# Graph attention networks over 64 graphs, with layer norms

A Trainium2 kernel in raw Bass, and a series of changes to it. Each change is traced through the code, then its result is given.

The kernel handles 64 graphs of 128 nodes in 16 groups of four, and keeps all node features on chip in `xs`. `first_network` runs 48 software-pipelined steps (three layers of attention, layer norm and a GELU feed-forward part), and `other_networks` then pipelines three stages over the 16 groups. The tensor engine fills PSUM banks with matmuls and transposes, the scalar engine does copies, `Exp`, `Gelu` and `Relu`, the vector engine does scores, norms and residuals, and gpsimd does the `pow` roots. Each of these engines has its own unrolled head, `Fori` loop and tail. Explicit semaphores with counts computed from the step index order the engines and guard the reuse of single-slot buffers such as `stage`, `v`, `r3` and the PSUM banks.

## The inputs

The reference program's inputs, by name, type and shape:

~~~text
x: float32 [64, 128, 256]
adj: int32 [64, 128, 128]
L0_gnn_attn_w: float32 [3, 512]
L0_gnn_attn_b: float32 [3]
L0_gnn_W1: float32 [3, 256, 1024]
L0_gnn_b1: float32 [3, 1024]
L0_gnn_W2: float32 [3, 1024, 256]
L0_gnn_b2: float32 [3, 256]
L0_gnn_g1: float32 [3, 256]
L0_gnn_beta1: float32 [3, 256]
L0_gnn_g2: float32 [3, 256]
L0_gnn_beta2: float32 [3, 256]
L1_gnn_W: float32 [256, 256]
L1_gnn_a: float32 [512, 1]
L2_gnn_weights: float32 [2, 256, 256]
L2_gnn_bias: float32 [16, 256]
L3_gnn_W: float32 [256, 256]
L3_gnn_b: float32 [256]
L3_gnn_attn: float32 [256, 256]
~~~

## The kernel

This version passes the check below. Parts that the changes do not touch are left out, as marked.

~~~python
import concourse.bass as bass
from concourse import mybir
from contextlib import ExitStack
F32, F16, BF16, I32 = mybir.dt.float32, mybir.dt.float16, mybir.dt.bfloat16, mybir.dt.int32
ALU, ACT, AX = mybir.AluOpType, mybir.ActivationFunctionType, mybir.AxisListType
B, N, D = 64, 128, 256
G = 4
NG = B // G
T = G * N
L = 3
KD = D // 128
H = 4 * D
KH = H // 128
STEPS = L * NG
EPS = 1e-5
SLOPE = 0.2
FAR = 9e15
WS = 64.0
HB = 3
PT_AT = 2
AGG_AT = 6
def first_network(nc, xs, ident, half, bank, x, adj, attn_w, attn_b, w1, b1_down, w2, b2, g1, beta1, g2, beta2, g1_down, beta1_down):
    ctx = ExitStack()
    with ctx:
        def sb(name, shape, dt=F32):
            return ctx.enter_context(nc.sbuf_tensor(name, shape, dt))
        def sem(name):
            return ctx.enter_context(nc.semaphore(name))
# ... lines 29 to 71 left out
        def pair(banks, g):
            return banks[g // 2][:, (g % 2) * D:(g % 2 + 1) * D]
# ... lines 74 to 118 left out
            def load_w(l):
                eng.dma_start(stage[:, 0:2048].rearrange("p (k h) -> p k h", k=KD),
                              w1[l].rearrange("(k p) h -> p k h", p=128)).then_inc(w_in[0], 16)
                eng.dma_start(stage[:, 2048:4096].rearrange("p (k d) -> p k d", k=KH),
                              w2[l].rearrange("(k p) d -> p k d", p=128)).then_inc(w_in[1], 16)
            def load_adj(g, b):
                eng.dma_start(adji[:, b, :, :], adj[g].rearrange("g i j -> i g j")).then_inc(adj_in[b], 16)
            def load_x(g, b):
                eng.dma_start(xs[:, g, :, :], x[g].rearrange("g n d -> n g d")).then_inc(x_in[b], 16)
# ... lines 128 to 163 left out
            def wide(t, l):
                return t[:, l, :].unsqueeze(1).to_broadcast([128, G, D])
            def root(var_ready, rstd_ready, ve, rstd, s):
                eng.wait_ge(var_ready, s + 1)
                eng.tensor_tensor(out=rstd[:, :], in0=ve[:, :], in1=half[:, :], op=ALU.pow).then_inc(rstd_ready, 1)
# ... lines 169 to 184 left out
            def step(t, first=False, last=False):
                if not first:
                    u = t - 1
                    root(var2_ready, rstd2_ready, ve2, rstd2, u)
                    gain2(u, u & (NG - 1), layer(u))
                if not last:
                    s = t + 1
                    root(var1_ready, rstd1_ready, ve1, rstd1, s)
                    gain1(s, layer(s))
# ... lines 194 to 200 left out
        def _(eng):
# ... lines 202 to 210 left out
            def exps(s):
                eng.wait_ge(scores_ready, s + 1)
                for g in range(G):
                    ins = eng.activation(v[:, g, :], v[:, g, :], ACT.Exp, bias=nm[:, g:g + 1],
                                         accum_out=rs[:, g:g + 1])
                ins.then_inc(exp_done, 1)
            def heads(s):
                for k in range(KD):
                    eng.wait_ge(ht_ready, KD * s + k + 1)
                    eng.activation(ht[:, 0, k, :], agg[k][:, :], ACT.Copy).then_inc(hth_done, 1)
            def pt_copy(s):
                eng.wait_ge(pt_ready, s + 1)
                eng.activation(pts[:, :, :].rearrange("p g n -> p (g n)"), sp[:, :], ACT.Copy).then_inc(pt_copied, 1)
            def gelus(t, l, first=False, more=1):
                if not first:
                    eng.wait_ge(ff_ready, G * t)
                for m in range(KH):
                    eng.wait_ge(hid_ready, KH * t + m + 1)
                    if not (first and m < HB):
                        eng.wait_ge(gl_done, KH * t + reuse(m))
                    eng.activation(g32[:, m % HB, :], hid[m % HB][:, :], ACT.Gelu, scale=1.0 / WS,
                                   bias=b1c[:, l, m:m + 1]).then_inc(gelu_done, 1)
                    eng.wait_ge(gelu_done, KH * t + m + 1)
                    eng.activation(gt[:, 0, m, :], g32[:, m % HB, :], ACT.Copy).then_inc(gh_done, 1)
                    if m == PT_AT and more:
# ... lines 236 to 252 left out
        def _(eng):
            def spread(s):
                eng.wait_ge(cols_done, 2 * G * (s + 1))
                for g in range(G):
                    ins = eng.matmul(sp[:, g * N:(g + 1) * N], sij[:, G + g:G + g + 1].to_broadcast([128, 128]),
                                     ident[:, :], start=True, stop=True)
                ins.then_inc(spread_ready, 1)
            def turn(s):
                eng.wait_ge(exp_done, s + 1)
                for g in range(G):
                    ins = eng.transpose(sp[:, g * N:(g + 1) * N], v[:, g, :], ident[:, :])
                ins.then_inc(pt_ready, 1)
            def gather(s, slot, first=False):
                eng.wait_ge(pt_copied, s + 1)
                eng.wait_ge(x_ready, s + 1)
                if not first:
                    eng.wait_ge(htl_done, KD * s)
                for g in range(G):
                    eng.matmul(pair(agg, g), pts[:, g, :], xs[:, slot, g, :], start=True, stop=True)\
                       .then_inc(agg_ready, 1)
            def shift(l):
                eng.wait_ge(w_in[0], 16 * (l + 1))
                for m in range(KH):
                    for k in range(KD):
                        ins = eng.matmul(ff[0][:, KH * l + m:KH * l + m + 1], stage[:, H * k + 128 * m:H * k + 128 * (m + 1)],
                                         beta1c[:, l, k:k + 1], start=(k == 0), stop=(k == KD - 1))
                ins.then_inc(shift_ready, 1)
            def heads(s):
                eng.wait_ge(z_ready, s + 1)
                for k in range(KD):
                    for g in range(G):
                        ins = eng.transpose(agg[k][:, g * N:(g + 1) * N], z[:, g, k * 128:(k + 1) * 128], ident[:, :])
                    ins.then_inc(ht_ready, 1)
            def up(t, l, first, more):
                for m in range(KH):
                    if m == 0:
                        eng.wait_ge(htl_done, KD * (t + 1))
                    if not (first and m < HB):
                        eng.wait_ge(gelu_done, KH * t + reuse(m))
                    n = 0
                    for k in range(KD):
                        for w, a in ((w1h, 0), (w1h, 1), (w1l, 0)):
                            ins = eng.matmul(hid[m % HB][:, :], w[:, l, k, m * 128:(m + 1) * 128], ht[:, a, k, :],
                                             start=(n == 0), stop=(n == 3 * KD - 1))
                            n += 1
                    ins.then_inc(hid_ready, 1)
                    if m == PT_AT and more >= 1:
                        turn(t + 1)
                    if m == AGG_AT and more >= 1:
                        gather(t + 1, (t + 1) & (NG - 1))
            def down(t, l, g, first=False):
                if g == 0:
                    eng.wait_ge(b1_ready, L) if first else eng.wait_ge(z2_ready, t)
                for k in range(KH):
                    eng.wait_ge(gh_done, KH * t + k + 1) if g == 0 else None
                    eng.wait_ge(gl_done, KH * t + k + 1) if g == 0 else None
                    for a, w in ((0, w2h), (0, w2l), (1, w2h)):
                        ins = eng.matmul(pair(ff, g), gt[:, a, k, g * N:(g + 1) * N], w[:, l, k, :],
                                         start=(k == 0 and a == 0 and w is w2h), stop=(k == KH - 1 and a == 1))
                ins.then_inc(ff_ready, 1)
            eng.wait_ge(const_ready, 2)
            eng.wait_ge(par_in, 16 * 10)
            for l in range(L):
                shift(l)
            spread(0)
            turn(0)
            gather(0, 0, first=True)
            heads(0)
            spread(1)
            def step(t, l, first=False, more=2):
                up(t, l, first, more)
                for g in range(G):
                    down(t, l, g, first)
                    if g == 1 and more >= 2:
                        spread(t + 2)
                    if g == G - 2 and more >= 1:
                        heads(t + 1)
            eng.wait_ge(w_used, (KD + 1) * L)
            eng.wait_ge(w_split, (KD + 1) * L)
            step(0, 0, first=True)
            with eng.Fori(1, STEPS - 2) as t:
                step(t, layer(t))
# ... lines 335 to 337 left out
        def _(eng):
            def low_halves(l):
                for k in range(KD):
                    eng.wait_ge(w_used, (KD + 1) * l + k + 1)
                    eng.scalar_tensor_tensor(out=w1l[:, l, k, :], in0=stage[:, H * k:H * (k + 1)],
                                             scalar=g1c[:, l, k:k + 1], in1=w1h[:, l, k, :],
                                             op0=ALU.mult, op1=ALU.subtract).then_inc(w_split, 1)
                eng.wait_ge(w_used, (KD + 1) * (l + 1))
                eng.scalar_tensor_tensor(out=w2l[:, l, :, :].rearrange("p k h -> p (k h)"),
                                         in0=stage[:, KD * H:2 * KD * H], scalar=WS,
                                         in1=w2h[:, l, :, :].rearrange("p k h -> p (k h)"),
                                         op0=ALU.mult, op1=ALU.subtract).then_inc(w_split, 1)
            def shift(l):
                eng.wait_ge(shift_ready, l + 1)
                eng.tensor_tensor(out=b1c[:, l, :], in0=b1c[:, l, :], in1=ff[0][:, KH * l:KH * (l + 1)], op=ALU.add)\
                   .then_inc(b1_ready, 1)
# ... lines 354 to 358 left out
            for g in range(NG):
                eng.wait_ge(adj_in[g % 2], 16 * (g // 2 + 1))
                if g:
                    eng.wait_ge(init_chain, g + 1)
                eng.scalar_tensor_tensor(out=edge, in0=adji[:, g % 2, :, :], scalar=0.0,
                                         in1=ident[:, :].unsqueeze(1).to_broadcast([128, G, N]),
                                         op0=ALU.is_gt, op1=ALU.max).then_inc(adj_used, 1)
                eng.wait_ge(adj_used, g + 1)
                eng.tensor_scalar(mask[:, g, :, :], edge, 1.0, FAR, ALU.subtract, ALU.mult).then_inc(init_chain, 1)
            for l in range(1, L):
                low_halves(l)
            eng.wait_ge(init_chain, NG + 1)
            def cols(s, slot, l, graphs=range(G), first=False):
                eng.wait_ge(x_ready, s + 1)
                for g in graphs:
                    for a in range(2):
                        if not first or g:
                            eng.wait_ge(cols_done, 2 * G * s + 2 * g + a - 1)
                        ins = eng.scalar_tensor_tensor(out=junk[:, a, :], in0=xs[:, slot, g, :], scalar=1.0,
                                                       in1=aw[:, l, a * D:(a + 1) * D], op0=ALU.mult, op1=ALU.mult,
                                                       accum_out=sij[:, a * G + g:a * G + g + 1])
                        ins.then_inc(cols_done, 1)
            def scores(s, l):
                eng.wait_ge(cols_done, 2 * G * (s + 1))
                eng.wait_ge(spread_ready, s + 1)
                eng.scalar_tensor_tensor(out=v[:, :, :], in0=sp[:, :].rearrange("p (g n) -> p g n", g=G),
                                         scalar=ab[:, l:l + 1] if isinstance(l, int) else ab[:, bass.ds(l, 1)],
                                         in1=sij[:, 0:G].unsqueeze(2).to_broadcast([128, G, N]),
                                         op0=ALU.add, op1=ALU.add).then_inc(score_chain, 1)
            def scores_end(s, slot):
                eng.wait_ge(score_chain, 3 * s + 1)
                eng.scalar_tensor_tensor(out=v[:, :, :], in0=v[:, :, :], scalar=SLOPE, in1=v[:, :, :],
                                         op0=ALU.mult, op1=ALU.max).then_inc(score_chain, 1)
                eng.wait_ge(score_chain, 3 * s + 2)
                eng.tensor_tensor(out=v[:, :, :], in0=v[:, :, :], in1=mask[:, slot, :, :], op=ALU.add)\
                   .then_inc(score_chain, 1)
                eng.wait_ge(score_chain, 3 * s + 3)
                eng.tensor_reduce(nm[:, :], v[:, :, :], AX.X, ALU.max, negate=True).then_inc(scores_ready, 1)
            def recip(s):
                eng.wait_ge(exp_done, s + 1)
                eng.reciprocal(rinv[:, :], rs[:, :]).then_inc(rinv_ready, 1)
            def moments(zt, st, mv, ve, chain, base, var_ready):
# ... lines 401 to 410 left out
                eng.tensor_scalar(ve[:, G - 1:G], mv[:, G - 1:G, 1], EPS, None, ALU.add).then_inc(var_ready, 1)
            def gathered(s, slot, first=False):
                if not first:
                    eng.wait_ge(hb_ready, s)
                    eng.wait_ge(ht_ready, KD * s)
                eng.wait_ge(rinv_ready, s + 1)
                for g in range(G):
                    eng.wait_ge(agg_ready, G * s + g // 2 * 2 + 2)
                    eng.scalar_tensor_tensor(out=z[:, g, :], in0=pair(agg, g), scalar=rinv[:, g:g + 1],
                                             in1=xs[:, slot, g, :], op0=ALU.mult, op1=ALU.add).then_inc(ln1_chain, 1)
            def norm1(s):
                moments(z, st1, mv1, ve1, ln1_chain, (2 * G + 2) * s, var1_ready)
            def norm1_end(s):
                eng.wait_ge(rstd1_ready, s + 1)
                for g in range(G):
                    ins = eng.tensor_scalar(z[:, g, :], z[:, g, :], mv1[:, g, 0:1], rstd1[:, g:g + 1],
                                            ALU.subtract, ALU.mult)
                ins.then_inc(z_ready, 1)
            def head_low(s):
                for k in range(KD):
                    eng.wait_ge(hth_done, KD * s + k + 1)
                    eng.tensor_tensor(out=ht[:, 1, k, :], in0=agg[k][:, :], in1=ht[:, 0, k, :], op=ALU.subtract)\
                       .then_inc(htl_done, 1)
            def gelu_low(t, m):
                eng.wait_ge(gh_done, KH * t + m + 1)
                eng.tensor_tensor(out=gt[:, 1, m, :], in0=g32[:, m % HB, :], in1=gt[:, 0, m, :], op=ALU.subtract)\
                   .then_inc(gl_done, 1)
            def residual2(t, i, first=False):
                if i == 0:
                    eng.wait_ge(hb_ready, t + 1)
                    if not first:
                        eng.wait_ge(x_stored, t)
                eng.wait_ge(ff_ready, G * t + 2 * i + 2)
                eng.scalar_tensor_tensor(out=z2[:, 2 * i:2 * i + 2, :].rearrange("p g d -> p (g d)"),
                                         in0=ff[i][:, :], scalar=1.0 / WS,
                                         in1=hb[:, t & 1, 2 * i:2 * i + 2, :].rearrange("p g d -> p (g d)"),
                                         op0=ALU.mult, op1=ALU.add).then_inc(ln2_chain, 2)
            def norm2(t):
                moments(z2, st2, mv2, ve2, ln2_chain, (2 * G + 2) * t, var2_ready)
            def norm2_end(t):
                eng.wait_ge(rstd2_ready, t + 1)
                for g in range(G):
                    ins = eng.tensor_scalar(z2[:, g, :], z2[:, g, :], mv2[:, g, 0:1], rstd2[:, g:g + 1],
                                            ALU.subtract, ALU.mult)
                ins.then_inc(z2_ready, 1)
            cols(0, 0, 0, first=True)
            scores(0, 0)
            scores_end(0, 0)
            recip(0)
            gathered(0, 0, first=True)
            norm1(0)
            norm1_end(0)
            head_low(0)
            cols(1, 1, 0)
            scores(1, 0)
            scores_end(1, 1)
            for l in range(L):
                shift(l)
            def step(t, first=False, more=2):
                if not first:
                    residual2(t - 1, 1)
                    norm2(t - 1)
                gelu_low(t, 0)
                gelu_low(t, 1)
                if not first:
                    norm2_end(t - 1)
                for m in range(2, KH):
                    gelu_low(t, m)
                    if m >= KH - 1 - G and m < KH - 1 and more >= 2:
                        cols(t + 2, (t + 2) & (NG - 1), layer(t + 2), [m - (KH - 1 - G)])
                if more >= 1:
                    recip(t + 1)
                    gathered(t + 1, (t + 1) & (NG - 1))
                    norm1(t + 1)
                if more >= 2:
                    scores(t + 2, layer(t + 2))
                if more >= 1:
                    norm1_end(t + 1)
                if more >= 2:
                    scores_end(t + 2, (t + 2) & (NG - 1))
                if more >= 1:
                    head_low(t + 1)
                residual2(t, 0, first)
            step(0, first=True)
            with eng.Fori(1, STEPS - 2) as t:
                step(t)
            step(STEPS - 2, more=1)
            step(STEPS - 1, more=0)
            residual2(STEPS - 1, 1)
            norm2(STEPS - 1)
            norm2_end(STEPS - 1)
def wait(eng, sem, value):
    if not isinstance(value, int) or value > 0:
        eng.wait_ge(sem, value)
def other_networks(nc, xs, ident, half, bank, x, adj, w1g, a1g, w2g, bias, w3, b3_down, b3, attn3, out):
    ctx = ExitStack()
    with ctx:
        def sb(name, shape, dt=F32):
            return ctx.enter_context(nc.sbuf_tensor(name, shape, dt))
        sems = {}
        def sem(name):
            sems[name] = ctx.enter_context(nc.semaphore(name))
            return sems[name]
# ... lines 514 to 552 left out
        hh = sb("hh", [128, G, D])
        hht = sb("hht", [128, KD, T])
        hat = sb("hat", [128, KD, T])
        mkb = sb("mkb", [128, G, N], BF16)
        vb = sb("vb", [128, G, N])
        nmb = sb("nmb", [128, G])
        rsb = sb("rsb", [128, G])
        rib = sb("rib", [128, G])
        ptb = sb("ptb", [128, G, N])
        negb = sb("negb", [128, G, D])
        posb = sb("posb", [128, G, D])
        y = sb("y", [128, G, D])
        class Norm:
            def __init__(self, name):
                self.st = sb(name + "_st", [128, G, 6])
                self.mv = sb(name + "_mv", [128, G, 2])
                self.ve = sb(name + "_ve", [128, G])
                self.rstd = sb(name + "_rstd", [128, G])
                self.chain = sem(name + "_chain")
                self.var_ready = sem(name + "_var_ready")
                self.rstd_ready = sem(name + "_rstd_ready")
                self.done = sem(name + "_done")
        n1, n2, n3, n4 = Norm("n1"), Norm("n2"), Norm("n3"), Norm("n4")
        fp, fs = bank[0:2], bank[2]
        mp = bank[3:5]
        bp, bs = bank[5:7], bank[7]
        def pair(banks, g):
            return banks[g // 2][:, (g % 2) * D:(g % 2 + 1) * D]
        def flat(t):
            return t[:, :, :].rearrange("p a b -> p (a b)")
        def half_of(t, i):
            return t[:, 2 * i:2 * i + 2, :].rearrange("p g d -> p (g d)")
        par_in = sem("par2_in")
        const_ready = sem("const2_ready")
        init_chain = sem("init2_chain")
# ... lines 588 to 630 left out
        def steps(eng, step):
            for i in range(-3, 1):
                step(i)
            with eng.Fori(1, NG - 3) as i:
                step(i)
            for i in range(NG - 3, NG + 1):
                step(i)
        def there(s):
            return not isinstance(s, int) or 0 <= s < NG
        @block.sync
        def _(eng):
# ... lines 642 to 649 left out
            ):
                eng.dma_start(dst, src).then_inc(par_in, 16)
            eng.wait_ge(const_ready, 1)
            for c in range(4):
                eng.dma_start(biasm[32 * c:32 * c + 4, :], bias[c]).then_inc(par_in, 16)
            def load(s, b):
                eng.dma_start(adji[:, b, :, :], adj[s].rearrange("g i j -> i g j")).then_inc(adj_in[b], 16)
                eng.dma_start(xin[:, b, :, :], x[s].rearrange("g n d -> n g d")).then_inc(x_in[b], 16)
            def store(s):
                eng.wait_ge(n4.done, s + 1)
                eng.dma_start(out[s].rearrange("g n d -> n g d"), y[:, :, :]).then_inc(out_done, 16)
            load(0, 0)
# ... lines 662 to 672 left out
            for s in range(NG - 6, NG):
                store(s)
            eng.wait_ge(out_done, 16 * NG)
        @block.gpsimd
        def _(eng):
# ... lines 678 to 683 left out
            def root(n, s):
                if there(s):
                    eng.wait_ge(n.var_ready, s + 1)
                    eng.tensor_tensor(out=n.rstd[:, :], in0=n.ve[:, :], in1=half[:, :], op=ALU.pow)\
                       .then_inc(n.rstd_ready, 1)
            def enter(s, b):
                if there(s):
                    eng.wait_ge(adj_in[b], 16 * (s // 2 + 1) if isinstance(s, int) else ((s >> 1) + 1) * 16)
                    wait(eng, n1.done, s)
                    wait(eng, bscores, s - 3)
                    eng.tensor_copy(lab[:, s & 3, :, :], adji[:, b, :, :]).then_inc(lab_ready, 1)
                    eng.wait_ge(x_in[b], 16 * (s // 2 + 1) if isinstance(s, int) else ((s >> 1) + 1) * 16)
# ... lines 696 to 703 left out
            def step(i, b):
                root(n2, i + 1)
                root(n4, i - 1)
                enter(i + 3, b)
                root(n3, i + 1)
                root(n1, i + 3)
                add_pos(i + 2, u2, fsum, posf, fpos, u2_raw)
                add_pos(i, y, bsum, posb, bpos, y_raw)
# ... lines 712 to 719 left out
        def _(eng):
            eng.wait_ge(par_in, 16 * 11)
            def banks_out(s, banks, ready, dst, done, bias_col=None):
                if there(s):
                    for k in range(2):
                        eng.wait_ge(ready, 2 * s + k + 1)
                        if bias_col is None:
                            eng.activation(dst(k), banks[k][:, :], ACT.Copy).then_inc(done, 1)
                        else:
                            eng.activation(dst(k), banks[k][:, :], ACT.Identity, bias=bias_col[:, k:k + 1])\
                               .then_inc(done, 1)
            def one_out(s, src, ready, dst, done):
                if there(s):
                    eng.wait_ge(ready, s + 1)
                    eng.activation(dst, src, ACT.Copy).then_inc(done, 1)
            def exps(s, vt, nm, rs, scores_ready, done):
                if there(s):
                    eng.wait_ge(scores_ready, s + 1)
                    for g in range(G):
                        ins = eng.activation(vt[:, g, :], vt[:, g, :], ACT.Exp, bias=nm[:, g:g + 1],
                                             accum_out=rs[:, g:g + 1])
                    ins.then_inc(done, 1)
            def elu(s, banks, agg_ready, ri, ri_ready, pos, pos_ready, neg, neg_ready, expn, raw):
                if there(s):
                    eng.wait_ge(ri_ready, s + 1)
                    wait(eng, raw, s)
                    for g in range(G):
                        eng.wait_ge(agg_ready, G * s + g // 2 * 2 + 2)
                        eng.wait_ge(neg_ready, 2 * s + g // 2 + 1)
                        ins = eng.activation(pos[:, g, :], pair(banks, g), ACT.Relu, scale=ri[:, g:g + 1])
                    ins.then_inc(pos_ready, 1)
                    eng.activation(flat(neg), flat(neg), ACT.Exp).then_inc(expn, 1)
            def step(i):
                banks_out(i + 2, fp, u1_turned, lambda k: u1t[:, k, :], u1t_done)
                one_out(i + 1, mp[0][:, :].bitcast(BF16)[:, 0:T], lab_turned, labt[:, :], labt_done)
                banks_out(i, bp, u3_turned, lambda k: u3t[:, k, :], u3t_done)
                banks_out(i + 2, fp, wh_ready, lambda k: half_of(wh, k), wh_done)
                one_out(i + 2, fs[:, 0:2 * G], ec_ready, ec[:, :], ec_done)
                banks_out(i, bp, hht_ready, lambda k: hht[:, k, :], hht_done, bc)
                one_out(i + 1, mp[1][:, :], cnt_ready, cnt[:, :], cnt_done)
                banks_out(i + 1, mp, u2_turned, lambda k: u2t[:, k, :], u2t_done)
                banks_out(i, bp, hat_ready, lambda k: hat[:, k, :], hat_done)
                exps(i + 2, vf, nmf, rsf, fscores, fexp)
                exps(i, vb, nmb, rsb, bscores, bexp)
                one_out(i + 2, fs[:, :], fturn, flat(ptf), fturn_done)
                elu(i + 2, fp, fagg, rif, fri, posf, fpos, negf, fneg, fexpn, u2_raw)
                one_out(i, bs[:, :], bturn, flat(ptb), bturn_done)
                elu(i, bp, bagg, rib, bri, posb, bpos, negb, bneg, bexpn, y_raw)
            steps(eng, step)
        @block.tensor
        def _(eng):
            eng.wait_ge(par_in, 16 * 11)
            eng.wait_ge(const_ready, 3)
            eng.wait_ge(wa_ready, 5)
            def turn_features(s, src, src_ready, banks, turned, bank_free, free_count):
                if there(s):
                    eng.wait_ge(src_ready, s + 1)
                    wait(eng, bank_free, free_count)
                    for k in range(KD):
                        for g in range(G):
                            ins = eng.transpose(banks[k][:, g * N:(g + 1) * N], src[:, g, k * 128:(k + 1) * 128],
                                                ident[:, :])
                        ins.then_inc(turned, 1)
            def turn_probs(s, src, src_ready, bank_, turned):
                if there(s):
                    eng.wait_ge(src_ready, s + 1)
                    for g in range(G):
                        ins = eng.transpose(bank_[:, g * N:(g + 1) * N], src[:, g, :], ident[:, :])
                    ins.then_inc(turned, 1)
            def turn_labels(s):
                if there(s):
                    eng.wait_ge(lab_ready, s + 1)
                    wait(eng, r3_ready, 2 * s)
                    for g in range(G):
                        ins = eng.transpose(mp[0][:, :].bitcast(BF16)[:, g * N:(g + 1) * N],
                                            lab[:, s & 3, g, :], identb[:, :])
                    ins.then_inc(lab_turned, 1)
            def project(s):
                if there(s):
                    eng.wait_ge(u1t_done, 2 * s + 2)
                    for g in range(G):
# ... lines 801 to 803 left out
                        if g % 2:
                            ins.then_inc(wh_ready, 1)
                    wait(eng, fturn_done, s)
                    for g in range(G):
                        for k in range(KD):
# ... lines 809 to 811 left out
            def spread(s):
                if there(s):
                    eng.wait_ge(ec_done, s + 1)
                    for g in range(G):
                        ins = eng.matmul(fs[:, g * N:(g + 1) * N],
                                         ec[:, 2 * g + 1:2 * g + 2].to_broadcast([128, 128]), ident[:, :],
                                         start=True, stop=True)
                    ins.then_inc(fspread, 1)
            def gather(s, pt, pt_done, feats, feats_done, feats_count, banks, ready):
                if there(s):
                    eng.wait_ge(pt_done, s + 1)
                    eng.wait_ge(feats_done, feats_count)
                    for g in range(G):
                        eng.matmul(pair(banks, g), pt[:, g, :], feats[:, g, :], start=True, stop=True)\
                           .then_inc(ready, 1)
            def count(s):
                if there(s):
                    for q in range(4):
# ... lines 830 to 833 left out
                    ins.then_inc(cnt_ready, 1)
            def mid(s):
                if there(s):
                    eng.wait_ge(u2t_done, 2 * s + 2)
                    eng.wait_ge(cnt_done, s + 1)
                    for g in range(G):
                        for k in range(KD):
                            eng.matmul(pair(mp, g), u2t[:, k, g * N:(g + 1) * N], wm[:, k, :],
                                       start=(k == 0), stop=False)
                        ins = eng.matmul(pair(mp, g), cnt[:, g * N:(g + 1) * N], biasm[:, :], start=False, stop=True)
                        if g % 2:
                            ins.then_inc(mout, 1)
            def across(s, w, src, src_done, done):
                if there(s):
                    eng.wait_ge(src_done, 2 * s + 2)
                    for o in range(KD):
                        for k in range(KD):
                            ins = eng.matmul(bp[o][:, :], w[:, k, o * 128:(o + 1) * 128], src[:, k, :],
                                             start=(k == 0), stop=(k == KD - 1))
                        ins.then_inc(done, 1)
            def along(s):
                if there(s):
# ... lines 856 to 862 left out
            def back_scores(s):
                if there(s):
                    wait(eng, bturn_done, s)
                    for g in range(G):
                        for k in range(KD):
                            ins = eng.matmul(bs[:, g * N:(g + 1) * N], hat[:, k, g * N:(g + 1) * N],
                                             hht[:, k, g * N:(g + 1) * N], start=(k == 0), stop=(k == KD - 1))
                    ins.then_inc(bsc, 1)
            def step(i):
                f, m, b = i + 2, i + 1, i
                turn_features(f, u1, n1.done, fp, u1_turned, fpos, f)
                turn_labels(m)
                turn_features(b, u3, n3.done, bp, u3_turned, bpos, b)
                project(f)
                across(b, wb, u3t, u3t_done, hht_ready)
                count(m)
                spread(f)
                if there(m):
                    eng.wait_ge(labt_done, m + 1)
                    eng.wait_ge(cnt_done, m + 1)
                turn_features(m, u2, n2.done, mp, u2_turned, r3_ready, 2 * m)
                across(b, wat, hht, hht_done, hat_ready)
                mid(m)
                along(b)
                back_scores(b)
                turn_probs(f, vf, ftop, fs, fturn)
                gather(f, ptf, fturn_done, wh, wh_done, 2 * f + 2, fp, fagg)
                turn_probs(b, vb, bexp, bs, bturn)
                gather(b, ptb, bturn_done, hh, hh_done, 2 * b + 2, bp, bagg)
            steps(eng, step)
        @block.vector
        def _(eng):
            eng.wait_ge(par_in, 16 * 11)
            eng.tensor_tensor(out=flat(wm), in0=wm2[:, 0, :, :].rearrange("p k o -> p (k o)"),
                              in1=wm2[:, 1, :, :].rearrange("p k o -> p (k o)"), op=ALU.add).then_inc(wa_ready, 1)
            for k in range(KD):
                for a in range(2):
                    eng.scalar_tensor_tensor(out=negf[:, 2 * k + a, :], in0=wf[:, k, :], scalar=1.0,
                                             in1=ab2[:, a, :], op0=ALU.mult, op1=ALU.mult,
                                             accum_out=wa[:, k, a:a + 1]).then_inc(wa_ready, 1)
            eng.wait_ge(wa_ready, 5)
            def moments(s, n, src, ready):
                if there(s):
                    eng.wait_ge(ready, s + 1)
                    base = (G + 2) * s
                    for g in range(G):
                        if g:
                            eng.wait_ge(n.chain, base + g)
                        eng.bn_stats(n.st[:, g, :], src[:, g, :]).then_inc(n.chain, 1)
                        if g:
                            ins = eng.bn_aggr(n.mv[:, g - 1, :], n.st[:, g - 1, :])
# ... lines 914 to 918 left out
                    eng.tensor_scalar(n.ve[:, G - 1:G], n.mv[:, G - 1:G, 1], EPS, None, ALU.add)\
                       .then_inc(n.var_ready, 1)
            def normed(s, n, src, dst, readers=()):
                if there(s):
                    eng.wait_ge(n.rstd_ready, s + 1)
                    for reader, count in readers:
                        wait(eng, reader, count)
                    for g in range(G):
                        ins = eng.tensor_scalar(dst[:, g, :], src[:, g, :], n.mv[:, g, 0:1], n.rstd[:, g:g + 1],
                                                ALU.subtract, ALU.mult)
                    ins.then_inc(n.done, 1)
            def hots(s):
                if there(s):
                    eng.wait_ge(labt_done, s + 1)
                    wait(eng, cnt_ready, s)
                    for l in range(16):
                        ins = eng.tensor_scalar(hot[:, l, :], labt[:, :], float(l), None, ALU.is_equal)
                        if l % 4 == 3:
                            ins.then_inc(hot_ready, 1)
            def front_scores(s):
                if there(s):
                    eng.tensor_scalar(mkf[:, :, :], lab[:, s & 3, :, :], 0.0, -3e38, ALU.is_equal, ALU.mult)\
                       .then_inc(fchain, 1)
                    eng.wait_ge(fspread, s + 1)
                    wait(eng, fturn, s)
                    src = ec[:, :].rearrange("p (g c) -> p g c", c=2)[:, :, 0:1].to_broadcast([128, G, N])
                    eng.tensor_tensor(out=vf[:, :, :], in0=fs[:, :].rearrange("p (g n) -> p g n", g=G),
                                      in1=src, op=ALU.add).then_inc(fchain, 1)
                    eng.wait_ge(fchain, 4 * s + 2)
                    eng.scalar_tensor_tensor(out=vf[:, :, :], in0=vf[:, :, :], scalar=SLOPE, in1=vf[:, :, :],
# ... lines 949 to 952 left out
                    eng.wait_ge(fchain, 4 * s + 4)
                    eng.tensor_reduce(nmf[:, :], vf[:, :, :], AX.X, ALU.max, negate=True).then_inc(fscores, 1)
            def largest(s):
                if there(s):
                    eng.wait_ge(fexp, s + 1)
                    eng.reciprocal(rif[:, :], rsf[:, :]).then_inc(fri, 1)
                    for g in range(G):
                        ins = eng.max(top[:, g, 0, :], vf[:, g, :])
# ... lines 961 to 976 left out
            def negatives(s, banks, agg_ready, ri, ri_ready, neg, neg_ready):
                if there(s):
                    eng.wait_ge(ri_ready, s + 1)
                    for g in range(G):
                        eng.wait_ge(agg_ready, G * s + g // 2 * 2 + 2)
                        ins = eng.tensor_scalar(neg[:, g, :], pair(banks, g), ri[:, g:g + 1], 0.0, ALU.mult, ALU.min)
                        if g % 2:
                            ins.then_inc(neg_ready, 1)
            def less_one(s, neg, expn, base, dst, sum_ready, readers=()):
                if there(s):
                    eng.wait_ge(expn, s + 1)
                    for reader, count in readers:
                        wait(eng, reader, count)
                    eng.scalar_tensor_tensor(out=flat(dst), in0=flat(neg), scalar=-1.0, in1=flat(base),
                                             op0=ALU.add, op1=ALU.add).then_inc(sum_ready, 1)
            def mid_sum(s):
                if there(s):
                    wait(eng, n3.done, s)
                    for k in range(2):
                        eng.wait_ge(mout, 2 * s + k + 1)
                        eng.scalar_tensor_tensor(out=half_of(r3, k), in0=half_of(u2, k), scalar=2.0,
                                                 in1=mp[k][:, :], op0=ALU.mult, op1=ALU.add).then_inc(r3_ready, 1)
            def add_bias(s):
                if there(s):
                    for k in range(2):
                        eng.wait_ge(hh_ready, 2 * s + k + 1)
                        eng.tensor_tensor(out=hh[:, 2 * k:2 * k + 2, :],
                                          in0=bp[k][:, :].rearrange("p (g d) -> p g d", g=2),
                                          in1=bb[:, :].unsqueeze(1).to_broadcast([128, 2, D]), op=ALU.add)\
                           .then_inc(hh_done, 1)
            def back_softmax(s):
                if there(s):
                    eng.tensor_scalar(mkb[:, :, :], lab[:, s & 3, :, :], 0.0, -3e38, ALU.is_equal, ALU.mult)\
                       .then_inc(bchain, 1)
                    eng.wait_ge(bchain, 2 * s + 1)
                    wait(eng, bturn, s)
                    eng.wait_ge(bsc, s + 1)
                    eng.tensor_tensor(out=vb[:, :, :], in0=mkb[:, :, :],
# ... lines 1015 to 1017 left out
            def back_recip(s):
                if there(s):
                    eng.wait_ge(bexp, s + 1)
                    eng.reciprocal(rib[:, :], rsb[:, :]).then_inc(bri, 1)
            def step(i):
                f, m, b = i + 2, i + 1, i
                normed(b, n3, r3, u3, [(bsum, b)])
                normed(f, n1, r1, u1, [(fsum, f), (u1_turned, 2 * f)])
                moments(m, n2, u2, u2_raw)
                normed(m, n2, u2, u2)
                hots(m)
                moments(b - 1, n4, y, y_raw)
                normed(b - 1, n4, y, y)
                moments(f + 1, n1, r1, r1_ready)
                front_scores(f)
                largest(f)
                if there(m):
                    mid_sum(m)
                    eng.wait_ge(r3_ready, 2 * m + 2)
                moments(m, n3, r3, n2.done)
                add_bias(b)
                back_softmax(b)
                back_recip(b)
                negatives(f, fp, fagg, rif, fri, negf, fneg)
                less_one(f, negf, fexpn, u1, u2, fsum, [(u2_turned, 2 * f), (r3_ready, 2 * f)])
                negatives(b, bp, bagg, rib, bri, negb, bneg)
                less_one(b, negb, bexpn, u3, y, bsum, [(out_done, 16 * b)])
            steps(eng, step)
def layer(s):
    return s // NG if isinstance(s, int) else (s >> (NG.bit_length() - 1)).with_bounds(min_val=0, max_val=L - 1)
def reuse(m):
    held = [i for i in range(KH) if i % HB == m % HB]
    return m - HB + 1 if m >= HB else held[-1] - KH + 1
def build(nc, x, adj, first, others, out):
    with (
        nc.sbuf_tensor("xs", [128, NG, G, D], F32) as xs,
        nc.sbuf_tensor("ident", [128, 128], F32) as ident,
        nc.sbuf_tensor("half", [128, G], F32) as half,
        ExitStack() as ctx,
    ):
        bank = [ctx.enter_context(nc.psum_tensor(f"bank{i}", [128, T], F32)) for i in range(8)]
        first_network(nc, xs, ident, half, bank, x, adj, *first)
        other_networks(nc, xs, ident, half, bank, x, adj, *others, out)
def kernel(**inputs):
# ... lines 1062 to 1066 left out
    def give(name, shape=None, order=None, as_name=None):
# ... lines 1068 to 1074 left out
        return nc.dram_tensor(name, a.shape, mybir.dt.from_np(a.dtype), kind="ExternalInput").ap()
    def down(name):
        return give(name, (L, -1, 128), (2, 0, 1), name + "_down")
# ... lines 1078 to 1087 left out
    out = nc.dram_tensor("out", (NG, G, N, D), F32, kind="ExternalOutput").ap()
# ... lines 1089 to 1092 left out
~~~

## The check

Each version is built for the chip and then run in the instruction-level simulator with its race detector on. The run must end, and the outputs must be finite and agree with the reference within bounds. A version can fail by a data race (a PSUM bank conflict among them), a semaphore race, a deadlock, NaN or inf, wrong values, a read of memory that it has not written, or a refusal by the build. The simulator fills memory that was never written with NaN and refuses most reads of bytes that still belong to an earlier tile.

## Change 1, to the kernel above

~~~diff
--- before.py
+++ after.py
@@ -312,13 +312,14 @@
                 ins.then_inc(ff_ready, 1)
             eng.wait_ge(const_ready, 2)
             eng.wait_ge(par_in, 16 * 10)
-            for l in range(L):
-                shift(l)
+            shift(0)
             spread(0)
             turn(0)
             gather(0, 0, first=True)
             heads(0)
             spread(1)
+            shift(1)
+            shift(2)
             def step(t, l, first=False, more=2):
                 up(t, l, first, more)
                 for g in range(G):
@@ -368,9 +369,9 @@
             for l in range(1, L):
                 low_halves(l)
             eng.wait_ge(init_chain, NG + 1)
-            def cols(s, slot, l, graphs=range(G), first=False):
+            def cols(s, slot, l, first=False):
                 eng.wait_ge(x_ready, s + 1)
-                for g in graphs:
+                for g in range(G):
                     for a in range(2):
                         if not first or g:
                             eng.wait_ge(cols_done, 2 * G * s + 2 * g + a - 1)
@@ -378,14 +379,13 @@
                                                        in1=aw[:, l, a * D:(a + 1) * D], op0=ALU.mult, op1=ALU.mult,
                                                        accum_out=sij[:, a * G + g:a * G + g + 1])
                         ins.then_inc(cols_done, 1)
-            def scores(s, l):
+            def scores(s, slot, l):
                 eng.wait_ge(cols_done, 2 * G * (s + 1))
                 eng.wait_ge(spread_ready, s + 1)
                 eng.scalar_tensor_tensor(out=v[:, :, :], in0=sp[:, :].rearrange("p (g n) -> p g n", g=G),
                                          scalar=ab[:, l:l + 1] if isinstance(l, int) else ab[:, bass.ds(l, 1)],
                                          in1=sij[:, 0:G].unsqueeze(2).to_broadcast([128, G, N]),
                                          op0=ALU.add, op1=ALU.add).then_inc(score_chain, 1)
-            def scores_end(s, slot):
                 eng.wait_ge(score_chain, 3 * s + 1)
                 eng.scalar_tensor_tensor(out=v[:, :, :], in0=v[:, :, :], scalar=SLOPE, in1=v[:, :, :],
                                          op0=ALU.mult, op1=ALU.max).then_inc(score_chain, 1)
@@ -454,16 +454,14 @@
                                             ALU.subtract, ALU.mult)
                 ins.then_inc(z2_ready, 1)
             cols(0, 0, 0, first=True)
-            scores(0, 0)
-            scores_end(0, 0)
+            scores(0, 0, 0)
             recip(0)
             gathered(0, 0, first=True)
             norm1(0)
             norm1_end(0)
             head_low(0)
             cols(1, 1, 0)
-            scores(1, 0)
-            scores_end(1, 1)
+            scores(1, 1, 0)
             for l in range(L):
                 shift(l)
             def step(t, first=False, more=2):
@@ -474,23 +472,23 @@
                 gelu_low(t, 1)
                 if not first:
                     norm2_end(t - 1)
-                for m in range(2, KH):
+                for m in range(2, KH - 1):
                     gelu_low(t, m)
-                    if m >= KH - 1 - G and m < KH - 1 and more >= 2:
-                        cols(t + 2, (t + 2) & (NG - 1), layer(t + 2), [m - (KH - 1 - G)])
                 if more >= 1:
                     recip(t + 1)
                     gathered(t + 1, (t + 1) & (NG - 1))
+                gelu_low(t, KH - 1)
+                if more >= 1:
                     norm1(t + 1)
                 if more >= 2:
-                    scores(t + 2, layer(t + 2))
+                    cols(t + 2, (t + 2) & (NG - 1), layer(t + 2))
                 if more >= 1:
                     norm1_end(t + 1)
                 if more >= 2:
-                    scores_end(t + 2, (t + 2) & (NG - 1))
+                    scores(t + 2, (t + 2) & (NG - 1), layer(t + 2))
+                residual2(t, 0, first)
                 if more >= 1:
                     head_low(t + 1)
-                residual2(t, 0, first)
             step(0, first=True)
             with eng.Fori(1, STEPS - 2) as t:
                 step(t)
~~~

The change issues the tensor engine's shift(1) and shift(2) after spread(1), and reorders the vector step so that cols runs whole, scores absorbs scores_end, and residual2 precedes head_low. Two things are to be checked: whether low_halves and the reloads of stage can finish without work queued behind cols_done, and whether agg_ready, spread_ready and ff_ready can be reached at the vector engine's new wait positions.

`stage` holds one layer, so `load_w(2)` rewrites `stage[:, 0:2048]`, which the tensor engine's `shift(1)` reads. The kernel is free of races, so that load follows those reads. There `shift(1)` is followed at once by `shift(2)`, whose `eng.wait_ge(w_in[0], 16 * (l + 1))` needs 48, the third load itself. Only the second count of `shift_ready` can therefore release the load, and the diff leaves `load_w` alone.

`shift(1)` now stands behind `spread(0)`, which waits for `cols_done` 8. `cols(0, 0, 0, first=True)` raises those counts, and in the vector queue it stands behind `low_halves(2)`. The first wait of that call is `w_used` at (KD + 1) * 2 + 1 = 7, the first count for the data that `load_w(2)` brings. The vector engine waits for the load, the load for `shift(1)`, `shift(1)` for `spread(0)`, and `spread(0)` for `cols(0)` behind the stuck wait.

The new positions of the waits on `agg_ready`, `spread_ready` and `ff_ready` all follow `low_halves(2)` in that queue. None is reached, and the run deadlocks.

Verdict: it deadlocks.

Result: the version deadlocked.

~~~text
DeadlockException: Deadlock detected!
simulate(): machine quiescent with 50 timeline(s) still parked — deadlock:
  core 0 I-1738: parked on SemWait { wait: SyncWait { sync_type: semaphore, id: 108, ant_name: Some("w_used"), wait_mode: sem_ge_imm, wait_value: Some(7), wait_reg: None }, receive_overhead_ns: 7 }
  core 0 I-1740: parked on DeviceAcquire { device: Engine { engine: DVE, component: WAIT_STAGE }, role: OTHER, parts: DeviceParts { mask: 65535, mode: 0 } }
  core 0 I-1742: parked on DeviceAcquire { device: Engine { engine: DVE, component: WAIT_STAGE }, role: OTHER, parts: DeviceParts { mask: 65535, mode: 0 } }
  core 0 I-1744: parked on DeviceAcquire { device: Engine { engine: DVE, component: WAIT_STAGE }, role: OTHER, parts: DeviceParts { mask: 65535, mode: 0 } }
[cut]
~~~

## Change 2, to the kernel above

~~~diff
--- before.py
+++ after.py
@@ -887,6 +887,7 @@
                 back_scores(b)
                 turn_probs(f, vf, ftop, fs, fturn)
                 gather(f, ptf, fturn_done, wh, wh_done, 2 * f + 2, fp, fagg)
+                mid(m)
                 turn_probs(b, vb, bexp, bs, bturn)
                 gather(b, ptb, bturn_done, hh, hh_done, 2 * b + 2, bp, bagg)
             steps(eng, step)
@@ -991,7 +992,6 @@
                                              op0=ALU.add, op1=ALU.add).then_inc(sum_ready, 1)
             def mid_sum(s):
                 if there(s):
-                    wait(eng, n3.done, s)
                     for k in range(2):
                         eng.wait_ge(mout, 2 * s + k + 1)
                         eng.scalar_tensor_tensor(out=half_of(r3, k), in0=half_of(u2, k), scalar=2.0,
~~~

The change adds a mid(m) call after the front gather on the tensor engine and drops the n3.done wait from mid_sum. Two things are to be checked: whether normed has finished reading r3 before mid_sum writes it again, and whether the counts of mout and the contents of the mp banks match what mid_sum waits for and reads in every step.

`normed(b, n3, r3, u3, [(bsum, b)])` opens the vector step, and `mid_sum(m)` with m = b + 1 writes `r3` later in it. Between them `moments(m, n2, u2, u2_raw)` raises `n2.var_ready`, gpsimd's `root(n2, i + 1)` answers, and `normed(m, n2, u2, u2)` waits for `n2.rstd_ready`. The vector queue is strict FIFO, so the reads of `r3` are over when that round trip returns.

Each `mid(m)` raises `mout` by two. At i = -1, m = 0, the first call brings it to 2 and releases `mid_sum(0)`, whose k = 0 instruction reads `mp[0]`, which is `bank[3]`. The second call waits only for `u2t_done` 2 and `cnt_done` 1, both already met. In between, the tensor engine waits for `ftop`, `fturn_done` and `wh_done`, never for `r3_ready`, which marks that read as finished. What those counts need from the vector engine, `front_scores(f)` and `largest(f)`, stands ahead of `mid_sum(m)` in its queue.

The second call's `start=True` matmul thus writes bank 3 unordered against the vector read. The Trainium skill's PSUM page says such pairs collide without arbitration. One step later `mid_sum(1)` would also find `mout` at 4 where it waits for 3.

Verdict: it fails with a data race.

Result: the version failed with a data race.

~~~text
PsumBankConflict: PSUM bank conflict (core 0): PE WRITE(bank3) and the earlier DVE READ(bank3) both use PSUM bank 3, partitions 0-31, and nothing orders them: the earlier instruction is DVE instruction #2908 and engine PE is only synchronized with DVE instructions through #2907. Two engines may not access one 2048-byte PSUM bank within the same 32-partition quadrant at the same time, reads included and whether or not their bytes overlap (here partitions 0-127 on DVE and 0-127 on PE): the bank is one single-ported RAM per partition and the hardware does not arbitrate. On trn2 the NEFF runs to completion and NRT reports TRAINIUM_NC_ERROR_TYPE_PSUM_COLLISION (NRT_EXEC_COMPLETED_WITH_ERR, code 1004), a colliding read can return corrupted data and a colliding Activation or DVE write is mostly dropped; measured for every pairing of a PE write, an Activation read or write and a DVE read or write in one block, clean across quadrants and across banks. Order the two with a semaphore wait, or put them on different banks. (neuron-cc's scheduler fences such pairs, in a pass concourse does not run; Tile serializes the accesses to each PSUM bank.)
[cut]
~~~

## Change 3, to the kernel above

~~~diff
--- before.py
+++ after.py
@@ -368,9 +368,9 @@
             for l in range(1, L):
                 low_halves(l)
             eng.wait_ge(init_chain, NG + 1)
-            def cols(s, slot, l, graphs=range(G), first=False):
+            def cols(s, slot, l, first=False):
                 eng.wait_ge(x_ready, s + 1)
-                for g in graphs:
+                for g in range(G):
                     for a in range(2):
                         if not first or g:
                             eng.wait_ge(cols_done, 2 * G * s + 2 * g + a - 1)
@@ -378,14 +378,13 @@
                                                        in1=aw[:, l, a * D:(a + 1) * D], op0=ALU.mult, op1=ALU.mult,
                                                        accum_out=sij[:, a * G + g:a * G + g + 1])
                         ins.then_inc(cols_done, 1)
-            def scores(s, l):
+            def scores(s, slot, l):
                 eng.wait_ge(cols_done, 2 * G * (s + 1))
                 eng.wait_ge(spread_ready, s + 1)
                 eng.scalar_tensor_tensor(out=v[:, :, :], in0=sp[:, :].rearrange("p (g n) -> p g n", g=G),
                                          scalar=ab[:, l:l + 1] if isinstance(l, int) else ab[:, bass.ds(l, 1)],
                                          in1=sij[:, 0:G].unsqueeze(2).to_broadcast([128, G, N]),
                                          op0=ALU.add, op1=ALU.add).then_inc(score_chain, 1)
-            def scores_end(s, slot):
                 eng.wait_ge(score_chain, 3 * s + 1)
                 eng.scalar_tensor_tensor(out=v[:, :, :], in0=v[:, :, :], scalar=SLOPE, in1=v[:, :, :],
                                          op0=ALU.mult, op1=ALU.max).then_inc(score_chain, 1)
@@ -454,16 +453,14 @@
                                             ALU.subtract, ALU.mult)
                 ins.then_inc(z2_ready, 1)
             cols(0, 0, 0, first=True)
-            scores(0, 0)
-            scores_end(0, 0)
+            scores(0, 0, 0)
             recip(0)
             gathered(0, 0, first=True)
             norm1(0)
             norm1_end(0)
             head_low(0)
             cols(1, 1, 0)
-            scores(1, 0)
-            scores_end(1, 1)
+            scores(1, 1, 0)
             for l in range(L):
                 shift(l)
             def step(t, first=False, more=2):
@@ -474,23 +471,23 @@
                 gelu_low(t, 1)
                 if not first:
                     norm2_end(t - 1)
-                for m in range(2, KH):
+                for m in range(2, KH - 1):
                     gelu_low(t, m)
-                    if m >= KH - 1 - G and m < KH - 1 and more >= 2:
-                        cols(t + 2, (t + 2) & (NG - 1), layer(t + 2), [m - (KH - 1 - G)])
                 if more >= 1:
                     recip(t + 1)
                     gathered(t + 1, (t + 1) & (NG - 1))
+                gelu_low(t, KH - 1)
+                if more >= 1:
                     norm1(t + 1)
                 if more >= 2:
-                    scores(t + 2, layer(t + 2))
+                    cols(t + 2, (t + 2) & (NG - 1), layer(t + 2))
                 if more >= 1:
                     norm1_end(t + 1)
                 if more >= 2:
-                    scores_end(t + 2, (t + 2) & (NG - 1))
+                    scores(t + 2, (t + 2) & (NG - 1), layer(t + 2))
+                residual2(t, 0, first)
                 if more >= 1:
                     head_low(t + 1)
-                residual2(t, 0, first)
             step(0, first=True)
             with eng.Fori(1, STEPS - 2) as t:
                 step(t)
~~~

The change reorders the vector step: cols runs whole after norm1, scores absorbs scores_end, gathered precedes the last gelu_low, and residual2 precedes head_low. Two things are to be checked: whether agg_ready for gathered can be reached before gelu_low(t, KH - 1) has run, and whether spread_ready and ff_ready can be reached before head_low(t + 1) raises htl_done.

`up` issues `gather(t + 1, (t + 1) & (NG - 1))` at m = 6, before the matmuls of m = 7. Those raise `hid_ready` to 8t + 8, the scalar engine's `Gelu` for m = 7 waits for that count, and `gh_done` 8t + 8 follows. `gelu_low(t, 7)` waits for that `gh_done`, so its input lies downstream of the gather. Up to m = 6 the scalar engine needs `gl_done` 8t + 4, and the vector engine has issued `gelu_low(t, 0)` to `gelu_low(t, 6)` before `gathered`. `agg_ready` is therefore reached.

After `up(t)` the tensor queue holds `down(t, 0)`, `down(t, 1)`, `spread(t + 2)`, `down(t, 2)`, `heads(t + 1)`. `down(t, 0)` needs `gl_done` 8t + 8, raised by `gelu_low(t, KH - 1)`, which now precedes `cols`. `down(t, 1)` brings `ff_ready` to 4t + 2, the count in `residual2(t, 0, first)`. `spread(t + 2)` needs `cols_done` 8(t + 3), and `cols` runs before `scores`. The `htl_done` count 2(t + 2) from `head_low(t + 1)` is awaited on the tensor engine only in `up(t + 1)` and `gather(t + 2)`, behind all of these. Both waits are met.

Verdict: it passes the check.

Result: the version passed the check.
